# A change to a kernel

A Trainium2 kernel in raw Bass. Each change is traced through the code before it is run; then its result is given, and at the end why.

## The inputs

From the reference program:

~~~python
kernel_name = 'mk_gnn_preln_d2_gnn_r32_d9e01e'
~~~

The reference program's inputs, by name, type and shape:

~~~text
x: float32 [3125, 64]
src: int32 [103125]
dst: int32 [103125]
edge_attr_16: float32 [103125, 16]
edge_type_8: int32 [103125]
edge_weight1: float32 [103125, 1]
L0_gnn_weight: float32 [8, 64, 64]
L0_gnn_h_bias: float32 [64]
L0_gnn_loop_weight: float32 [64, 64]
L1_gnn_weights: float32 [5, 64, 128]
L1_gnn_biases: float32 [5, 64]
L1_gnn_edge_ws: float32 [5, 128, 16]
L1_gnn_edge_bs: float32 [5, 128]
L1_gnn_atts: float32 [5, 2, 128]
~~~

## The kernel

This version passes the check below. Parts that the changes do not touch are left out, as marked.

~~~python
from contextlib import ExitStack, contextmanager
import concourse.bass as bass
from concourse import mybir
ALU = mybir.AluOpType
ACT = mybir.ActivationFunctionType
AX = mybir.AxisListType.X
F32 = mybir.dt.float32
BF16 = mybir.dt.bfloat16
I32 = mybir.dt.int32
U16 = mybir.dt.uint16
P = 128
N, D = 3125, 64
NB = (N + P - 1) // P
NPAD = NB * P
NFULL = N // P
NREST = N - NFULL * P
E = 103125
R = 8
EF = 16
LAYERS, HEADS = 5, 2
NEG_SLOPE = 0.2
LN_EPS = 1e-5
BIG = 1e30
TE, KE = 125, 11
GE = E // (TE * KE)
BUF3 = 3
assert GE * TE * KE == E and GE % BUF3 == 0
G = 8
NG = 104
NT = NG * G
SL = NT * P
GS = G * P
assert NT >= (E + (P - 1) * NB) // P + 1
TURN = 26
NIT = NG // TURN
assert NIT * TURN == NG
NRB = G
TURNS = 4
W_PAY = EF + 4
UNITS = W_PAY // TURNS
ACC = 100
PER_BANK = 5
BANK = 512
NBANK = NB // PER_BANK
EA1 = EF + 1
LOOP = D + HEADS * EA1
XC = HEADS * D + 2 * HEADS
LB = 8
LH = LB // 2
PER_LAYER = 216
FILL_ROWS = SL // P // 16
SB = (NB + 3) // 4
HB = ((NB + 7) // 8, (NB + 3) // 8)
TC = (NT + P - 1) // P
CHUNKS = [(c, min(P, NT - c * P)) for c in range(TC)]
NODE_BATCHES = [(b, min(4, NB - b)) for b in range(0, NB, 4)]
class Order:
    def __init__(self, eng, sem):
        self.eng, self.sem, self.base, self.n = eng, sem, 0, 0
    def step(self, ins):
        self.n += 1
        ins.then_inc(self.sem, 1)
    def settle(self):
        self.eng.wait_ge(self.sem, self.base + self.n)
    def link(self, ins):
        self.step(ins)
        self.settle()
    @contextmanager
    def loop(self, count, per):
        base, n = self.base, self.n
        with self.eng.Fori(0, count) as i:
            self.base, self.n = base + n + i * per, 0
            yield i
            assert self.n == per, (self.n, per)
        self.base, self.n = base, n + count * per
def build_gnn(nc, x, src, dst, edge_attr_16, edge_type_8, edge_weight1, L0_gnn_weight, L0_gnn_h_bias,
              L0_gnn_loop_weight, L1_gnn_weights, L1_gnn_biases, L1_gnn_edge_ws, L1_gnn_edge_bs, L1_gnn_atts, out):
    def dram(name, shape, dt=F32):
        return nc.dram_tensor(name, shape, dt, kind="Internal").ap()
# ... lines 80 to 83 left out
    ce_dram = dram("ce_dram", [LAYERS, P, HEADS * NT])
# ... lines 85 to 89 left out
    with ExitStack() as ctx:
        def sb(name, shape, dt=F32, where=ctx):
            return where.enter_context(nc.sbuf_tensor(name, shape, dt))
        def sem(name):
            return ctx.enter_context(nc.semaphore(name))
        ps = ctx.enter_context(nc.psum_tensor("ps", [P, 8, BANK], F32))
        ident = sb("ident", [P, P])
        iota_row = sb("iota_row", [P, P])
        iota_col = sb("iota_col", [P, 1])
        ones = sb("ones", [P, P])
        zeros = sb("zeros", [P, BANK])
        gate = sb("gate", [P, 1], I32)
        gate2 = sb("gate2", [P, 1])
        gate_act = sb("gate_act", [P, 2])
        x_res = sb("x_res", [P, NB, D])
        h_sb = sb("h_sb", [P, NB, D])
# ... lines 106 to 109 left out
        lone = sb("lone", [P, NB])
        tile0 = sb("tile0", [P, NB])
        mean = sb("mean", [P, NB])
        var = sb("var", [P, NB])
        w_ext = sb("w_ext", [D, LAYERS, XC])
        edge_w = sb("edge_w", [HEADS * EA1, LAYERS, D])
        bias_out = sb("bias_out", [P, LAYERS, D])
        att_bias = sb("att_bias", [P, LAYERS, HEADS])
        with ExitStack() as prep:
            rows16 = sb("rows16", [GE, 2, KE * TE], U16, prep)
# ... lines 120 to 130 left out
            before = sb("before", [P, P], F32, prep)
# ... lines 132 to 155 left out
                same = sb("same", [TE, BUF3, KE, TE], BF16, stage)
        idx_stage = sb("idx_stage", [P, TURN * G], I32)
        ring = sb("ring", [P, TURN * G * P])
        ring0 = ring[:, 0:TURN * G * D].rearrange("p (t c) -> p t c", c=D)
        left_over = ring[:, TURN * G * D:]
        back_size = 2 * P * W_PAY
        back = left_over[0:NG, 0:back_size].rearrange("p (q c) -> p q c", q=2)
# ... lines 163 to 205 left out
        with ExitStack() as zero:
            node_terms = sb("node_terms", [P, NB, 4], F32, zero)
            loop_w = sb("loop_w", [P, NB, HEADS], F32, zero)
            s_src3 = sb("s_src3", [P, 3, HEADS, NB], BF16, zero)
            sj_part = sb("sj_part", [P, HEADS, LH * G], F32, zero)
            slot_vals = sb("slot_vals", [P, HEADS, NT], F32, zero)
            picked_n = sb("picked_n", [P, HEADS * NT], F32, zero)
            with ExitStack() as nodes:
                xt_sb = sb("xt_sb", [P, NB, HEADS * D], F32, nodes)
            filled = sb("filled", [P, GS, 4], F32, zero)
            with ExitStack() as stage:
                s_src = sb("s_src", [P, 2, HEADS, NB], F32, stage)
                hT_l = sb("hT_l", [D, NPAD], F32, stage)
            with ExitStack() as stage:
                lo_hot_n = sb("lo_hot_n", [P, LB, GS], BF16, stage)
                hi_hot_n = sb("hi_hot_n", [P, LB, G * NB], BF16, stage)
# ... lines 222 to 227 left out
                sums_in = sb("sums_in", [P, 2, G, ACC], F32, stage)
            with ExitStack() as stage:
                sums = sb("sums", [P, NB, ACC], F32, stage)
                sumsT = sb("sumsT", [HEADS * EA1, NPAD], F32, stage)
        loop_vals = picked_n[:].rearrange("p (h t) -> p h t", h=HEADS)
        sj_picked = picked_n[:, 0:LH * G * HEADS * NB].rearrange("p (q u h b) -> p q u h b", q=LH, u=G, h=HEADS)
        tmp_nodes = picked_n[:, 0:NB * D].rearrange("p (b d) -> p b d", d=D)
        scores, running, total = scores_all[:], run_total[:, 0], run_total[:, 1]
        consts_ready = sem("consts_ready")
        dve_steps = sem("dve_steps")
        act_steps = sem("act_steps")
        pe_steps = sem("pe_steps")
        pool_steps = sem("pool_steps")
        prep_over = sem("prep_over")
        slots_tiled = sem("slots_tiled")
        edges_in = sem("edges_in")
        x_in = sem("x_in")
        rows_out = sem("rows_out")
# ... lines 246 to 259 left out
        looked_up = sem("looked_up")
        pos_ready = sem("pos_ready")
        back_in = [sem(f"back_in{q}") for q in range(2)]
        back_used = sem("back_used")
        ea_out = [sem(f"ea_out{q}") for q in range(2)]
        staged = sem("staged")
        gathered = [sem(f"gathered{j}") for j in range(TURN)]
        sums_ready = sem("sums_ready")
        sums_used = sem("sums_used")
        hT_turned = sem("hT_turned")
        w0_in = sem("w0_in")
        h_ready = sem("h_ready")
        loop_done = sem("loop_done")
        acc_read = sem("acc_read")
        back_packed = sem("back_packed")
        back_turned = sem("back_turned")
        block_ready = sem("block_ready")
        row_cols_ready = sem("row_cols_ready")
        tiles_ready = sem("tiles_ready")
        tiles_iota = sem("tiles_iota")
        proj_done = sem("proj_done")
        tab0_out = sem("tab0_out")
        tab0_staged = sem("tab0_staged")
        off_ready = sem("off_ready")
        var_ready = sem("var_ready")
        std_ready = sem("std_ready")
        w1_in = sem("w1_in")
# ... lines 287 to 295 left out
        ce_filled = sem("ce_filled")
        ce_out = sem("ce_out")
        ce_in = sem("ce_in")
        xt_back = sem("xt_back")
        hT_ready = [sem(f"hT_ready{q}") for q in range(2)]
# ... lines 301 to 316 left out
        xt_copied = sem("xt_copied")
# ... lines 318 to 333 left out
        wturned = sem("wturned")
        wcopied = sem("wcopied")
        ea_in = [sem(f"ea_in{q}") for q in range(2)]
        sums_copied = sem("sums_copied")
        sums_turned = sem("sums_turned")
        sumsT_ready = sem("sumsT_ready")
        edge_out_done = sem("edge_out_done")
        out_done = sem("out_done")
        init_out = sem("init_out")
        payload_free = sem("payload_free")
        x_done = sem("x_done")
# ... lines 345 to 351 left out
        def by_tile(line):
            whole = (NT // P) * P * P
            return (line[0:whole].rearrange("(c t e) -> t c e", t=P, e=P),
                    line[whole:SL].rearrange("(t e) -> t e", e=P))
        def bank(b, rows, cols, start=0):
            return ps[0:rows, b, start:start + cols]
        def acc_all(c0, c1):
            return ps[:, 0:NBANK, 0:PER_BANK * ACC].rearrange("p k (b c) -> p k b c", c=ACC)[:, :, :, c0:c1]
        @block.gpsimd
        def _(pool):
            order = Order(pool, pool_steps)
            nc.gpsimd.iota(iota_row[:], [[1, P]], base=0, channel_multiplier=0,
                           allow_small_or_imprecise_dtypes=True)
            nc.gpsimd.iota(iota_col[:], [[1, 1]], base=0, channel_multiplier=1,
                           allow_small_or_imprecise_dtypes=True)
            nc.gpsimd.iota(spare_row[:], [[P, NB]], base=SL, channel_multiplier=1,
                           allow_small_or_imprecise_dtypes=True)
            nc.gpsimd.memset(ones[:], 1.0)
            nc.gpsimd.memset(ones16[:], 1.0)
            nc.gpsimd.memset(zeros[:], 0.0)
            nc.gpsimd.memset(zeros16[:], 0.0)
            order.step(nc.gpsimd.memset(gate[:], 0))
            nc.gpsimd.memset(empty_slots[:], 0.0)
            nc.gpsimd.memset(x_res[:, NFULL, :], 0.0).then_inc(consts_ready, 1)
            pool.wait_ge(init_out, 32)
            def arrived(semaphore, value):
                pool.wait_ge(semaphore, value)
                order.settle()
                order.step(nc.gpsimd.tensor_tensor(gate[:], gate[:], gate[:], ALU.add))
            with order.loop(GE // BUF3, BUF3) as i:
                for q in range(BUF3):
                    arrived(pos_ready, i * BUF3 + q + 1)
                    for k in range(KE):
                        pool.indirect_dma_start(
                            slots, bass.IndirectOffsetOnAxis(ap=pos[:, q, k:k + 1], axis=0),
                            payload[:, q, k * W_PAY:(k + 1) * W_PAY], None).then_inc(scat[q], 16)
            pool.wait_ge(prep_over, 1)
            nc.gpsimd.iota(iota_tile[:], [[1, G], [G, NG]], base=0, channel_multiplier=0,
                           allow_small_or_imprecise_dtypes=True).then_inc(tiles_iota, 1)
            def gather(table, ring_rows, it):
                for j in range(TURN):
                    arrived(staged, it * TURN + j + 1)
                    for t in range(j * G, (j + 1) * G):
                        pool.indirect_dma_start(
                            ring_rows[:, t, :], None, table,
                            bass.IndirectOffsetOnAxis(ap=idx_stage[:, t:t + 1], axis=0),
                        ).then_inc(gathered[j], 16)
            pool.wait_ge(tab0_out, 16 * (NB + 1))
            with order.loop(NIT, TURN) as i:
                gather(tab0_rows, ring0, i)
            with order.loop(LAYERS, 2 + NG) as l:
                arrived(fill_ready, l + 1)
                for b in range(NB):
                    pool.indirect_dma_start(
                        fill_dram, bass.IndirectOffsetOnAxis(ap=start_row[:, b:b + 1], axis=0),
                        node_terms[:, b, :], None).then_inc(fill_out, 16)
                arrived(tab1_out, l * 16 + 16)
                with order.loop(NIT, TURN) as i:
                    gather(tab1, ring_rows, (l + 1) * NIT + i)
        @block.sync
        def _(sp):
# ... lines 413 to 454 left out
            sp.wait_ge(w1_zeroed, 1)
            sp.dma_start(w_ext[:, :, 0:HEADS * D], L1_gnn_weights.rearrange("l i o -> i l o")).then_inc(w1_in, 16)
            sp.dma_start(edge_nat[:], L1_gnn_edge_ws.rearrange("l c f -> c l f")).then_inc(w1_in, 16)
            sp.dma_start(bias_out[:], L1_gnn_biases.rearrange("l c -> (l c)").partition_broadcast(P)).then_inc(w1_in, 16)
            with nc.allow_non_contiguous_dma(reason="small weights, turned"):
                sp.dma_start(edge_bias[:], L1_gnn_edge_bs.rearrange("l c -> c l")).then_inc(w1_in, 16)
                for h in range(HEADS):
                    for side in range(2):
                        sp.dma_start(att[h * D:(h + 1) * D, :, side * HEADS + h],
                                     L1_gnn_atts[:, h, side * D:(side + 1) * D].rearrange("l c -> c l")).then_inc(w1_in, 16)
                    for l in range(LAYERS):
                        sp.dma_start(edge_w[h * EA1:h * EA1 + EF, l, :],
                                     L1_gnn_edge_ws[l, h * D:(h + 1) * D, :].rearrange("c f -> f c")).then_inc(w1_in, 16)
                    sp.dma_start(edge_w[h * EA1 + EF:(h + 1) * EA1, :, :],
                                 L1_gnn_edge_bs[:, h * D:(h + 1) * D].unsqueeze(0)).then_inc(w1_in, 16)
            sp.wait_ge(edge_att_ready, 1)
            for k in range(G):
                sp.dma_start(edge_att8[k * EF:(k + 1) * EF, k, :], edge_att[:]).then_inc(edge_att8_in, 16)
            sp.wait_ge(keys_ready, 1)
            whole, left = by_tile(lo_dram)
# ... lines 475 to 479 left out
            def load_features(turns, i, j):
                sp.wait_ge(ea_used, turns * TURN + j + 1)
                sp.dma_start(ea_in_sb[:, j % 2, :],
                             ea_dram[:, bass.ds(i * (TURN * G * EF) + j * G * EF, G * EF)]).then_inc(ea_in[j % 2], 16)
# ... lines 484 to 495 left out
            with sp.Fori(0, LAYERS) as l:
                with sp.Fori(0, NG // LB) as i:
                    for q in range(LB // 2):
                        if q == 0:
                            sp.wait_ge(s_src_ready, l + 1)
                            sp.wait_ge(xt_copied, l * SB + SB)
                        sp.wait_ge(sj_read, l * NG + i * LB + 2 * q + 2)
                        pair = slice(2 * q, 2 * q + 2)
                        sp.dma_start(lo_hot_n[:, pair, :],
# ... lines 505 to 517 left out
        def _(pe):
# ... lines 519 to 575 left out
            def project(b):
                pe.wait_ge(block_ready, b + 1)
                nc.tensor.matmul(bank(7, P, R * D), hT_block[:], w_types[:],
                                 start=True, stop=True).then_inc(proj_done, 1)
# ... lines 580 to 583 left out
            def turn_lines(columns, b0, done):
                for c, rows in CHUNKS:
                    mm = nc.tensor.transpose(bank(b0 + c // 4, rows, P, (c % 4) * P), columns[:, c * P:c * P + rows], ident[:])
                mm.then_inc(done, 1)
            def turn_rows(columns, b0, done):
                for u in range(G):
                    mm = nc.tensor.transpose(bank(b0 + u // 4, NG, P, (u % 4) * P), columns[:, u * NG:(u + 1) * NG], ident[:])
                mm.then_inc(done, 1)
            def arrived(semaphore, value, b):
                pe.wait_ge(semaphore, value)
                nc.tensor.matmul(bank(b, P, 1), zeros[:, 0:P], zeros[:, 0:1], start=True, stop=True)
            columns_of = back.rearrange("g q (e w) -> g q w e", w=W_PAY)
            pe.wait_ge(prep_over, 1)
            with pe.Fori(0, NRB // 2) as i:
# ... lines 598 to 605 left out
            def zero_acc(waits):
                pe.wait_ge(acc_read, waits)
                for k in range(NBANK):
                    mm = nc.tensor.matmul(bank(k, P, PER_BANK * ACC), zeros[:, 0:P], zeros[:, 0:PER_BANK * ACC],
                                          start=True, stop=True)
                mm.then_inc(sums_used, 2)
            def edge_products(i, j):
                q = j % 2
                pe.wait_ge(ea_in[q], i * (8 * TURN) + (j // 2 + 1) * 16)
                nc.tensor.transpose(bank(5, P, P, q * P), ea_in_sb[:, q, :], ident[:]).then_inc(ea_back_turned, 1)
                arrived(ea_turned_ready, i * TURN + j + 1, 6)
                nc.tensor.matmul(bank(6, P, G * LAYERS * HEADS, q * P), ea_turned[:, q, :],
                                 edge_att8[:].rearrange("p k c -> p (k c)"), start=True, stop=True).then_inc(ce_done, 1)
            def add_up(onehot, sums_in, turn, i):
                for j in range(TURN):
                    q = j % 2
                    width = sums_in.shape[3]
                    if width == D:
                        edge_products(i, j)
                    _, offs = nc.values_load_multi_w_load_instructions(
                        tile_off[0:1, bass.ds(i * (TURN * G) + j * G, G)], engines=[mybir.EngineType.PE],
                        min_val=0, max_val=(NBANK - 1) * BANK + (PER_BANK - 1) * ACC)
                    pe.wait_ge(sums_ready, turn * TURN + j + 1)
                    for u in range(G):
                        mm = nc.tensor.matmul(
                            ps[:].rearrange("p k c -> p (k c)")[:, bass.ds(offs[u], width)],
                            onehot[:, q, u, :], sums_in[:, q, u, :],
                            start=False, stop=True, skip_group_check=True)
                    mm.then_inc(sums_used, 1)
# ... lines 635 to 655 left out
            pe.wait_ge(tiles_ready, 1)
            with pe.Fori(0, NIT) as i:
                add_up(onehot0, sums0, i, i)
            with pe.Fori(0, LAYERS) as l:
                arrived(h_ready, l + 2, 5)
                for n, (b0, nb) in enumerate(NODE_BATCHES):
                    if n >= 2:
                        arrived(hT_ready[n % 2], (l + 1) * HB[n % 2] + n // 2, 5 + n % 2)
                    for b in range(b0, b0 + nb):
                        mm = nc.tensor.transpose(bank(5 + n % 2, D, P, (b - b0) * P), h_sb[:, b, :], ident[:])
                    mm.then_inc(hT_turned, 1)
                for q in range(2):
                    arrived(hT_ready[q], (l + 2) * HB[q], 4)
                layer_w = w_ext[:, bass.ds(l, 1), :].rearrange("i o c -> i (o c)")
                for b in range(NB):
                    mm = nc.tensor.matmul(bank(4, P, 2 * HEADS, b * 2 * HEADS), hT_l[:, b * P:(b + 1) * P],
                                          layer_w[:, HEADS * D:XC], start=True, stop=True)
                mm.then_inc(at_done, 1)
                for n, (b0, nb) in enumerate(NODE_BATCHES):
                    if n >= 4:
# ... lines 676 to 690 left out
                                                      s_src3[:, k, :, :].rearrange("p h b -> p (h b)"),
                                                      start=(k == 0), stop=(k == 2))
                        mm.then_inc(sj_done, 1)
                arrived(vals_ready, l + 1, 0)
                for h in range(HEADS):
                    turn_rows(slot_vals[:, h, :], 2 * h, vals_turned)
                for r in range(5):
# ... lines 698 to 717 left out
                                     start=True, stop=True)
                with pe.Fori(0, NIT) as i:
                    add_up(onehot[:], sums_in[:], (l + 1) * NIT + i, i)
                for n in range(NB):
                    if n == 0:
                        arrived(sums_copied, l + 1, 5)
                    if n >= 8 and n % 4 == 0:
                        arrived(sumsT_ready, l * SB + n // 4 - 1, 5 + (n // 4) % 2)
                    mm = nc.tensor.transpose(bank(5 + (n // 4) % 2, HEADS * EA1, P, (n % 4) * P),
                                             sums[:, n, D:LOOP], ident[:])
                    if n % 4 == 3 or n == NB - 1:
                        mm.then_inc(sums_turned, 1)
                arrived(sumsT_ready, (l + 1) * SB, 0)
                for b in range(NB):
                    mm = nc.tensor.matmul(bank(b // 8, P, D, (b % 8) * D), sumsT[:, b * P:(b + 1) * P],
                                          edge_w[:, bass.ds(l, 1), :].rearrange("k o c -> k (o c)"),
                                          start=True, stop=True)
                mm.then_inc(edge_out_done, 1)
        @block.vector
        def _(dve):
            order = Order(dve, dve_steps)
            V = nc.vector
# ... lines 740 to 753 left out
            def layernorm(x_sums, h_out, centred, n):
                order.link(V.tensor_reduce(mean[:], x_sums[:], AX, ALU.add))
                order.link(V.tensor_scalar(mean[:], mean[:], -1.0 / D, None, ALU.mult))
                order.link(V.tensor_tensor(centred, x_sums[:], mean[:].unsqueeze(2).to_broadcast([P, NB, D]), ALU.add))
                order.link(V.tensor_tensor(h_out[:], centred, centred, ALU.mult))
                order.link(V.tensor_reduce(var[:], h_out[:], AX, ALU.add))
                V.tensor_scalar(var[:], var[:], 1.0 / D, LN_EPS, ALU.mult, ALU.add).then_inc(var_ready, 1)
                dve.wait_ge(std_ready, n)
                order.link(V.reciprocal(var[:], var[:]))
                order.link(V.tensor_tensor(centred, centred, var[:].unsqueeze(2).to_broadcast([P, NB, D]), ALU.mult))
                last = V.tensor_scalar(h_out[:], centred, 0.0, None, ALU.max)
                if n == 1:
                    last.then_inc(h_ready, 1)
                else:
                    order.link(last)
# ... lines 769 to 778 left out
            def edge_onehots(g, q):
                V.tensor_tensor(lo_hot[:, q, :, :], iota16[0:TE, :].unsqueeze(1).to_broadcast([TE, KE, P]),
                                edge_parts[:, 0, bass.ds(g, 1), :].rearrange("e o k -> e (o k)")
                                .unsqueeze(2).to_broadcast([TE, KE, P]), ALU.is_equal)
                return V.tensor_tensor(hi_hot[:, q, :, :], iota16[0:TE, 0:NB].unsqueeze(1).to_broadcast([TE, KE, NB]),
                                       edge_parts[:, 1, bass.ds(g, 1), :].rearrange("e o k -> e (o k)")
                                       .unsqueeze(2).to_broadcast([TE, KE, NB]), ALU.is_equal)
# ... lines 786 to 844 left out
            def add_bias(b):
                dve.wait_ge(proj_done, b + 1)
                dve.wait_ge(tab0_out, b * 16 + 16)
                V.tensor_tensor(tab0_sb[:].rearrange("p (r d) -> p r d", d=D),
                                bank(7, P, R * D).rearrange("p (r d) -> p r d", d=D),
                                bias_types[:].unsqueeze(1).to_broadcast([P, R, D]), ALU.add).then_inc(tab0_staged, 1)
# ... lines 851 to 903 left out
            dve.wait_ge(w1_turned, 1)
            V.tensor_copy(w_turned[:].rearrange("p l d -> p (l d)"), bank(5, P, LAYERS * D)).then_inc(w1_copied, 1)
            dve.wait_ge(w1_products, 1)
            V.tensor_copy(w_ext[:, :, HEADS * D:XC], bank(6, D, LAYERS * 2 * HEADS).rearrange("p (l c) -> p l c", l=LAYERS))
            V.tensor_copy(att_bias[:].rearrange("p l h -> p (l h)"), bank(6, P, LAYERS * HEADS, 64))
            V.tensor_copy(edge_att[:], bank(6, EF, LAYERS * HEADS, 32)).then_inc(edge_att_ready, 1)
            order.step(V.memset(keys[:], -1.0))
            order.link(V.tensor_scalar(hi_i[:], idx[:, 0:NT], 7, None, ALU.arith_shift_right))
# ... lines 912 to 969 left out
            order.link(V.tensor_copy(centred.rearrange("p (k b) d -> p k b d", b=PER_BANK), acc_all(0, D)))
            order.link(V.tensor_tensor(x_res[:], x_res[:], centred, ALU.add))
            layernorm(x_res, h_sb, centred, 2)
            dve.wait_ge(ce_out, 16)
            V.memset(gate2[:], 0.0).then_inc(sj_read, LB)
            def carry(columns, n, flags, backward, nothing, r, l):
                V.tensor_copy(carry_col[0:NG, 0:n], columns).then_inc(carry_cols, 1)
                dve.wait_ge(carry_turned, l * 5 + r + 1)
                rows = bank(7, n, NG)
                ops = (ALU.add, ALU.max) if nothing else (ALU.mult, ALU.add)
                if backward:
                    order.step(V.memset(carry_row[0:n, NG - 1:NG], nothing))
                    order.link(V.tensor_tensor_scan(carry_row[0:n, 0:NG - 1][:, ::-1], row_flags[0:n, flags, 1:NG][:, ::-1],
                                                    rows[:, 1:NG][:, ::-1], nothing, *ops))
                else:
                    order.step(V.memset(carry_row[0:n, 0:1], nothing))
                    order.link(V.tensor_tensor_scan(carry_row[0:n, 1:NG], row_flags[0:n, flags, 0:NG - 1],
                                                    rows[:, 0:NG - 1], nothing, *ops))
                V.memset(gate2[:], 0.0).then_inc(carry_rows, 1)
                dve.wait_ge(carry_back, l * 5 + r + 1)
                order.link(V.tensor_copy(carry_in[0:NG, 0:n], bank(7, NG, n, P)))
            def spread_back(values, spread, r, l):
                for h in range(HEADS):
                    order.step(V.tensor_tensor_scan(spread[:, h, ::-1], keep_back_neg[:, ::-1], values[:, h, ::-1], -BIG,
                                                    ALU.add, ALU.max))
                order.settle()
                carry(spread[:, :, 0], HEADS, 2, True, -BIG, r, l)
                for h in range(HEADS):
                    order.step(V.scalar_tensor_tensor(out=spread[:, h, :], in0=tail_neg[:], scalar=carry_in[0:NG, h:h + 1],
                                                      in1=spread[:, h, :], op0=ALU.add, op1=ALU.max))
                order.settle()
            with order.loop(LAYERS, PER_LAYER) as l:
                V.tensor_scalar(h_sb[:], h_sb[:], 0.0, None, ALU.max).then_inc(h_ready, 1)
                for n, (b0, nb) in enumerate(NODE_BATCHES):
                    if n % 2 == 0:
                        dve.wait_ge(hT_turned, (l + 1) * SB + n + 1)
                        V.tensor_copy(hT_l[:, b0 * P:(b0 + nb) * P], bank(5, D, nb * P)).then_inc(hT_ready[0], 1)
                dve.wait_ge(at_done, l + 1)
                at = bank(4, P, NB * 2 * HEADS).rearrange("p (b c) -> p b c", b=NB)
                at_dst, at_src = at[:, :, 0:HEADS], at[:, :, HEADS:]
# ... lines 1010 to 1122 left out
                dve.wait_ge(sums_used, (l + 1) * NG + NG + 2)
                order.link(V.tensor_copy(sums[:].rearrange("p (k b) c -> p k b c", b=PER_BANK), acc_all(0, ACC)))
                dve.wait_ge(xt_back, l * 16 + 16)
                weight_sums = sums[:, :, D:LOOP].rearrange("p b (h f) -> p b h f", h=HEADS)[:, :, :, EF]
                no_edges = lone[:].unsqueeze(2).to_broadcast([P, NB, HEADS])
                V.tensor_tensor(weight_sums, weight_sums, no_edges, ALU.add).then_inc(sums_copied, 1)
                order.link(V.tensor_tensor(loop_w[:], sums[:, :, LOOP:ACC], no_edges, ALU.add))
                for h in range(HEADS):
                    order.link(V.tensor_tensor(tmp_nodes, xt_sb[:, :, h * D:(h + 1) * D],
                                               loop_w[:, :, h:h + 1].to_broadcast([P, NB, D]), ALU.mult))
                    order.link(V.tensor_tensor(sums[:, :, 0:D], sums[:, :, 0:D], tmp_nodes, ALU.add))
                dve.wait_ge(edge_out_done, l + 1)
                order.link(V.tensor_tensor(tmp_nodes, ps[:].rearrange("p k c -> p (k c)")[:, 0:NB * D]
                                           .rearrange("p (b d) -> p b d", d=D), sums[:, :, 0:D], ALU.add))
                order.link(V.scalar_tensor_tensor(out=h_sb[:], in0=tmp_nodes, scalar=1.0 / HEADS,
                                                  in1=bias_out[:, bass.ds(l, 1), :].to_broadcast([P, NB, D]),
                                                  op0=ALU.mult, op1=ALU.add))
            V.tensor_tensor(x_res[:], x_res[:], h_sb[:], ALU.add).then_inc(x_done, 1)
        @block.scalar
        def _(act):
            order = Order(act, act_steps)
# ... lines 1144 to 1146 left out
            def free_payload(i, q):
                act.wait_ge(payload_free, i * BUF3 + q + BUF3)
                act.wait_ge(scat[q], i * (16 * KE) + 16 * KE)
                nc.scalar.copy(gate_act[:, 1:2], gate_act[:, 0:1]).then_inc(payload_free, 1)
            def store_table(b):
                act.wait_ge(tab0_staged, b + 1)
                act.dma_start(tab0_blocks[bass.ds(b, 1)].rearrange("o p c -> (o p) c"), tab0_sb[:]).then_inc(tab0_out, 16)
# ... lines 1154 to 1175 left out
            act.dma_start(ce_dram.rearrange("l p c -> p l c"),
                          ce_sb.rearrange("p (l h) t -> p l (h t)", h=HEADS)).then_inc(ce_out, 16)
            act.wait_ge(var_ready, 2)
            nc.scalar.activation(var[:], var[:], ACT.Sqrt).then_inc(std_ready, 1)
            def arrived(semaphore, value):
                act.wait_ge(semaphore, value)
                order.settle()
                order.step(nc.scalar.copy(gate_act[:, 1:2], gate_act[:, 0:1]))
            with order.loop(LAYERS, 1) as l:
                for n, (b0, nb) in enumerate(NODE_BATCHES):
                    if n % 2 == 1:
                        act.wait_ge(hT_turned, (l + 1) * SB + n + 1)
                        nc.scalar.copy(hT_l[:, b0 * P:(b0 + nb) * P], bank(6, D, nb * P)).then_inc(hT_ready[1], 1)
                act.dma_start(slot_vals[:].rearrange("p h t -> p (h t)"),
                              ce_dram[bass.ds(l, 1)].rearrange("o p c -> (o p) c")).then_inc(ce_in, 16)
                for n, (b0, nb) in enumerate(NODE_BATCHES):
                    act.wait_ge(xt_done, l * SB + n + 1)
                    nc.scalar.copy(xt_sb[:, b0:b0 + nb, :].rearrange("p b c -> p (b c)"),
                                   bank(n % 4, P, nb * HEADS * D)).then_inc(xt_copied, 1)
                act.wait_ge(xt_copied, l * SB + SB)
                act.dma_start(tab1.rearrange("(b p) c -> p b c", p=P), xt_sb[:]).then_inc(tab1_out, 16)
                act.wait_ge(fill_out, l * (16 * NB) + 16 * NB)
                act.wait_ge(tab1_out, l * 16 + 16)
# ... lines 1199 to 1205 left out
                for h in range(HEADS):
                    act.wait_ge(loops_turned, l * HEADS + h + 1)
                    nc.scalar.copy(loop_vals[:, h, :].rearrange("p (k c) -> p k c", k=2),
                                   ps[:, 4 + 2 * h:6 + 2 * h, 0:NT // 2]).then_inc(loops_copied, 1)
                act.dma_start(xt_sb[:], tab1.rearrange("(b p) c -> p b c", p=P)).then_inc(xt_back, 16)
                for n, (b0, nb) in enumerate(NODE_BATCHES):
                    act.wait_ge(sums_turned, l * SB + n + 1)
                    nc.scalar.copy(sumsT[:, b0 * P:(b0 + nb) * P],
                                   bank(5 + n % 2, HEADS * EA1, nb * P)).then_inc(sumsT_ready, 1)
_OUTS = [((N, D), "float32")]
_INS = ["x", "src", "dst", "edge_attr_16", "edge_type_8", "edge_weight1", "L0_gnn_weight", "L0_gnn_h_bias",
        "L0_gnn_loop_weight", "L1_gnn_weights", "L1_gnn_biases", "L1_gnn_edge_ws", "L1_gnn_edge_bs", "L1_gnn_atts"]
def kernel(**inputs):
# ... lines 1219 to 1224 left out
    for name in _INS:
        a = _np.ascontiguousarray(inputs[name])
        arrays[f"in_{name}_dram"] = a
        args.append(nc.dram_tensor(f"in_{name}_dram", a.shape, _mybir.dt.from_np(a.dtype), kind="ExternalInput").ap())
    for i, (shape, dtype) in enumerate(_OUTS):
        dt = _mybir.dt.from_np(_np.dtype(dtype))
        args.append(nc.dram_tensor(f"out_{i}_dram", shape, dt, kind="ExternalOutput").ap())
# ... lines 1232 to 1235 left out
~~~

## The check

Each version is built for the chip and then run in the instruction-level simulator with its race detector on. The run must end, and the outputs must be finite and agree with the reference within bounds. A version can fail by a data race, a semaphore race, a deadlock, NaN or inf, wrong values, a read of memory that it has not written, or a refusal by the build. The simulator fills memory that was never written with NaN and refuses most reads of bytes that still belong to an earlier tile.

## Change 1, to the kernel above

~~~diff
--- before.py
+++ after.py
@@ -47,7 +47,7 @@
 XC = HEADS * D + 2 * HEADS
 LB = 8
 LH = LB // 2
-PER_LAYER = 216
+PER_LAYER = 226
 FILL_ROWS = SL // P // 16
 SB = (NB + 3) // 4
 HB = ((NB + 7) // 8, (NB + 3) // 8)
@@ -112,8 +112,8 @@
         mean = sb("mean", [P, NB])
         var = sb("var", [P, NB])
         w_ext = sb("w_ext", [D, LAYERS, XC])
-        edge_w = sb("edge_w", [HEADS * EA1, LAYERS, D])
-        bias_out = sb("bias_out", [P, LAYERS, D])
+        w_out = sb("w_out", [LOOP + 1, LAYERS, D])
+        w_out_l = sb("w_out_l", [LOOP + 1, D])
         att_bias = sb("att_bias", [P, LAYERS, HEADS])
         with ExitStack() as prep:
             rows16 = sb("rows16", [GE, 2, KE * TE], U16, prep)
@@ -156,6 +156,8 @@
                 same = sb("same", [TE, BUF3, KE, TE], BF16, stage)
         idx_stage = sb("idx_stage", [P, TURN * G], I32)
         ring = sb("ring", [P, TURN * G * P])
+        hT_l = ring[0:D, 0:NPAD]
+        sumsT = ring[0:LOOP + 1, NPAD:2 * NPAD]
         ring0 = ring[:, 0:TURN * G * D].rearrange("p (t c) -> p t c", c=D)
         left_over = ring[:, TURN * G * D:]
         back_size = 2 * P * W_PAY
@@ -215,7 +217,6 @@
             filled = sb("filled", [P, GS, 4], F32, zero)
             with ExitStack() as stage:
                 s_src = sb("s_src", [P, 2, HEADS, NB], F32, stage)
-                hT_l = sb("hT_l", [D, NPAD], F32, stage)
             with ExitStack() as stage:
                 lo_hot_n = sb("lo_hot_n", [P, LB, GS], BF16, stage)
                 hi_hot_n = sb("hi_hot_n", [P, LB, G * NB], BF16, stage)
@@ -228,10 +229,9 @@
                 sums_in = sb("sums_in", [P, 2, G, ACC], F32, stage)
             with ExitStack() as stage:
                 sums = sb("sums", [P, NB, ACC], F32, stage)
-                sumsT = sb("sumsT", [HEADS * EA1, NPAD], F32, stage)
         loop_vals = picked_n[:].rearrange("p (h t) -> p h t", h=HEADS)
         sj_picked = picked_n[:, 0:LH * G * HEADS * NB].rearrange("p (q u h b) -> p q u h b", q=LH, u=G, h=HEADS)
-        tmp_nodes = picked_n[:, 0:NB * D].rearrange("p (b d) -> p b d", d=D)
+        loop_messages = picked_n[:, 0:2 * 4 * HEADS * D].rearrange("p (q b h d) -> p q b h d", q=2, h=HEADS, d=D)
         scores, running, total = scores_all[:], run_total[:, 0], run_total[:, 1]
         consts_ready = sem("consts_ready")
         dve_steps = sem("dve_steps")
@@ -334,10 +334,12 @@
         wturned = sem("wturned")
         wcopied = sem("wcopied")
         ea_in = [sem(f"ea_in{q}") for q in range(2)]
-        sums_copied = sem("sums_copied")
         sums_turned = sem("sums_turned")
         sumsT_ready = sem("sumsT_ready")
-        edge_out_done = sem("edge_out_done")
+        sums_full = sem("sums_full")
+        hT_done = sem("hT_done")
+        outT_done = sem("outT_done")
+        last_done = sem("last_done")
         out_done = sem("out_done")
         init_out = sem("init_out")
         payload_free = sem("payload_free")
@@ -455,7 +457,7 @@
             sp.wait_ge(w1_zeroed, 1)
             sp.dma_start(w_ext[:, :, 0:HEADS * D], L1_gnn_weights.rearrange("l i o -> i l o")).then_inc(w1_in, 16)
             sp.dma_start(edge_nat[:], L1_gnn_edge_ws.rearrange("l c f -> c l f")).then_inc(w1_in, 16)
-            sp.dma_start(bias_out[:], L1_gnn_biases.rearrange("l c -> (l c)").partition_broadcast(P)).then_inc(w1_in, 16)
+            sp.dma_start(w_out[LOOP:LOOP + 1, :, :], L1_gnn_biases.unsqueeze(0)).then_inc(w1_in, 16)
             with nc.allow_non_contiguous_dma(reason="small weights, turned"):
                 sp.dma_start(edge_bias[:], L1_gnn_edge_bs.rearrange("l c -> c l")).then_inc(w1_in, 16)
                 for h in range(HEADS):
@@ -463,9 +465,9 @@
                         sp.dma_start(att[h * D:(h + 1) * D, :, side * HEADS + h],
                                      L1_gnn_atts[:, h, side * D:(side + 1) * D].rearrange("l c -> c l")).then_inc(w1_in, 16)
                     for l in range(LAYERS):
-                        sp.dma_start(edge_w[h * EA1:h * EA1 + EF, l, :],
+                        sp.dma_start(w_out[D + h * EA1:D + h * EA1 + EF, l, :],
                                      L1_gnn_edge_ws[l, h * D:(h + 1) * D, :].rearrange("c f -> f c")).then_inc(w1_in, 16)
-                    sp.dma_start(edge_w[h * EA1 + EF:(h + 1) * EA1, :, :],
+                    sp.dma_start(w_out[D + h * EA1 + EF:D + (h + 1) * EA1, :, :],
                                  L1_gnn_edge_bs[:, h * D:(h + 1) * D].unsqueeze(0)).then_inc(w1_in, 16)
             sp.wait_ge(edge_att_ready, 1)
             for k in range(G):
@@ -498,7 +500,6 @@
                     for q in range(LB // 2):
                         if q == 0:
                             sp.wait_ge(s_src_ready, l + 1)
-                            sp.wait_ge(xt_copied, l * SB + SB)
                         sp.wait_ge(sj_read, l * NG + i * LB + 2 * q + 2)
                         pair = slice(2 * q, 2 * q + 2)
                         sp.dma_start(lo_hot_n[:, pair, :],
@@ -656,20 +657,21 @@
             pe.wait_ge(tiles_ready, 1)
             with pe.Fori(0, NIT) as i:
                 add_up(onehot0, sums0, i, i)
+            pe.wait_ge(h_ready, 2)
+            for n, (b0, nb) in enumerate(NODE_BATCHES):
+                if n >= 2:
+                    pe.wait_ge(hT_done, n - 1)
+                for b in range(b0, b0 + nb):
+                    mm = nc.tensor.transpose(bank(5 + n % 2, D, P, (b - b0) * P), h_sb[:, b, :], ident[:])
+                mm.then_inc(hT_turned, 1)
+            pe.wait_ge(hT_done, 2)
             with pe.Fori(0, LAYERS) as l:
-                arrived(h_ready, l + 2, 5)
+                layer_w = w_ext[:, bass.ds(l, 1), :].rearrange("i o c -> i (o c)")
                 for n, (b0, nb) in enumerate(NODE_BATCHES):
-                    if n >= 2:
-                        arrived(hT_ready[n % 2], (l + 1) * HB[n % 2] + n // 2, 5 + n % 2)
+                    arrived(hT_done, l * SB + n + 1, 4)
                     for b in range(b0, b0 + nb):
-                        mm = nc.tensor.transpose(bank(5 + n % 2, D, P, (b - b0) * P), h_sb[:, b, :], ident[:])
-                    mm.then_inc(hT_turned, 1)
-                for q in range(2):
-                    arrived(hT_ready[q], (l + 2) * HB[q], 4)
-                layer_w = w_ext[:, bass.ds(l, 1), :].rearrange("i o c -> i (o c)")
-                for b in range(NB):
-                    mm = nc.tensor.matmul(bank(4, P, 2 * HEADS, b * 2 * HEADS), hT_l[:, b * P:(b + 1) * P],
-                                          layer_w[:, HEADS * D:XC], start=True, stop=True)
+                        mm = nc.tensor.matmul(bank(4, P, 2 * HEADS, b * 2 * HEADS), hT_l[:, b * P:(b + 1) * P],
+                                              layer_w[:, HEADS * D:XC], start=True, stop=True)
                 mm.then_inc(at_done, 1)
                 for n, (b0, nb) in enumerate(NODE_BATCHES):
                     if n >= 4:
@@ -718,21 +720,28 @@
                                      start=True, stop=True)
                 with pe.Fori(0, NIT) as i:
                     add_up(onehot[:], sums_in[:], (l + 1) * NIT + i, i)
-                for n in range(NB):
-                    if n == 0:
-                        arrived(sums_copied, l + 1, 5)
-                    if n >= 8 and n % 4 == 0:
-                        arrived(sumsT_ready, l * SB + n // 4 - 1, 5 + (n // 4) % 2)
-                    mm = nc.tensor.transpose(bank(5 + (n // 4) % 2, HEADS * EA1, P, (n % 4) * P),
-                                             sums[:, n, D:LOOP], ident[:])
-                    if n % 4 == 3 or n == NB - 1:
+                for n in range(SB + 1):
+                    if n < SB:
+                        b0, nb = NODE_BATCHES[n]
+                        if n >= 2:
+                            pe.wait_ge(sumsT_ready, l * SB + n - 1)
+                        arrived(sums_full, l * SB + n + 1, 5 + n % 2)
+                        for b in range(b0, b0 + nb):
+                            mm = nc.tensor.transpose(bank(5 + n % 2, LOOP + 1, P, (b - b0) * P),
+                                                     sums[:, b, 0:LOOP + 1], ident[:])
                         mm.then_inc(sums_turned, 1)
-                arrived(sumsT_ready, (l + 1) * SB, 0)
-                for b in range(NB):
-                    mm = nc.tensor.matmul(bank(b // 8, P, D, (b % 8) * D), sumsT[:, b * P:(b + 1) * P],
-                                          edge_w[:, bass.ds(l, 1), :].rearrange("k o c -> k (o c)"),
-                                          start=True, stop=True)
-                mm.then_inc(edge_out_done, 1)
+                    if n > 0:
+                        b0, nb = NODE_BATCHES[n - 1]
+                        if n > 4:
+                            pe.wait_ge(hT_done, (l + 1) * SB + n - 4)
+                        arrived(sumsT_ready, l * SB + n, (n - 1) % 4)
+                        nc.tensor.matmul(bank((n - 1) % 4, D, nb * P), w_out_l[:], sumsT[:, b0 * P:(b0 + nb) * P],
+                                         start=True, stop=True).then_inc(outT_done, 1)
+            pe.wait_ge(hT_done, (LAYERS + 1) * SB)
+            for b in range(NB):
+                mm = nc.tensor.matmul(bank(b // 8, P, D, (b % 8) * D), sumsT[:, b * P:(b + 1) * P],
+                                      w_out[:, LAYERS - 1, :], start=True, stop=True)
+            mm.then_inc(last_done, 1)
         @block.vector
         def _(dve):
             order = Order(dve, dve_steps)
@@ -905,6 +914,9 @@
             V.tensor_copy(w_turned[:].rearrange("p l d -> p (l d)"), bank(5, P, LAYERS * D)).then_inc(w1_copied, 1)
             dve.wait_ge(w1_products, 1)
             V.tensor_copy(w_ext[:, :, HEADS * D:XC], bank(6, D, LAYERS * 2 * HEADS).rearrange("p (l c) -> p l c", l=LAYERS))
+            V.tensor_scalar(w_out[0:D, :, :], ident[0:D, 0:D].unsqueeze(1).to_broadcast([D, LAYERS, D]),
+                            1.0 / HEADS, None, ALU.mult)
+            V.tensor_scalar(w_out[D:LOOP, :, :], w_out[D:LOOP, :, :], 1.0 / HEADS, None, ALU.mult)
             V.tensor_copy(att_bias[:].rearrange("p l h -> p (l h)"), bank(6, P, LAYERS * HEADS, 64))
             V.tensor_copy(edge_att[:], bank(6, EF, LAYERS * HEADS, 32)).then_inc(edge_att_ready, 1)
             order.step(V.memset(keys[:], -1.0))
@@ -970,6 +982,11 @@
             order.link(V.tensor_copy(centred.rearrange("p (k b) d -> p k b d", b=PER_BANK), acc_all(0, D)))
             order.link(V.tensor_tensor(x_res[:], x_res[:], centred, ALU.add))
             layernorm(x_res, h_sb, centred, 2)
+            last = V.memset(gate2[:], 0.0)
+            last.then_inc(h_ready, 1)
+            for n, (b0, nb) in enumerate(NODE_BATCHES):
+                dve.wait_ge(hT_turned, SB + n + 1)
+                V.tensor_copy(hT_l[:, b0 * P:(b0 + nb) * P], bank(5 + n % 2, D, nb * P)).then_inc(hT_done, 1)
             dve.wait_ge(ce_out, 16)
             V.memset(gate2[:], 0.0).then_inc(sj_read, LB)
             def carry(columns, n, flags, backward, nothing, r, l):
@@ -999,11 +1016,6 @@
                                                       in1=spread[:, h, :], op0=ALU.add, op1=ALU.max))
                 order.settle()
             with order.loop(LAYERS, PER_LAYER) as l:
-                V.tensor_scalar(h_sb[:], h_sb[:], 0.0, None, ALU.max).then_inc(h_ready, 1)
-                for n, (b0, nb) in enumerate(NODE_BATCHES):
-                    if n % 2 == 0:
-                        dve.wait_ge(hT_turned, (l + 1) * SB + n + 1)
-                        V.tensor_copy(hT_l[:, b0 * P:(b0 + nb) * P], bank(5, D, nb * P)).then_inc(hT_ready[0], 1)
                 dve.wait_ge(at_done, l + 1)
                 at = bank(4, P, NB * 2 * HEADS).rearrange("p (b c) -> p b c", b=NB)
                 at_dst, at_src = at[:, :, 0:HEADS], at[:, :, HEADS:]
@@ -1123,21 +1135,26 @@
                 dve.wait_ge(sums_used, (l + 1) * NG + NG + 2)
                 order.link(V.tensor_copy(sums[:].rearrange("p (k b) c -> p k b c", b=PER_BANK), acc_all(0, ACC)))
                 dve.wait_ge(xt_back, l * 16 + 16)
+                no_edges = lone[:].unsqueeze(2).to_broadcast([P, NB, HEADS])
+                order.step(V.tensor_tensor(loop_w[:], sums[:, :, LOOP:ACC], no_edges, ALU.add))
                 weight_sums = sums[:, :, D:LOOP].rearrange("p b (h f) -> p b h f", h=HEADS)[:, :, :, EF]
-                no_edges = lone[:].unsqueeze(2).to_broadcast([P, NB, HEADS])
-                V.tensor_tensor(weight_sums, weight_sums, no_edges, ALU.add).then_inc(sums_copied, 1)
-                order.link(V.tensor_tensor(loop_w[:], sums[:, :, LOOP:ACC], no_edges, ALU.add))
-                for h in range(HEADS):
-                    order.link(V.tensor_tensor(tmp_nodes, xt_sb[:, :, h * D:(h + 1) * D],
-                                               loop_w[:, :, h:h + 1].to_broadcast([P, NB, D]), ALU.mult))
-                    order.link(V.tensor_tensor(sums[:, :, 0:D], sums[:, :, 0:D], tmp_nodes, ALU.add))
-                dve.wait_ge(edge_out_done, l + 1)
-                order.link(V.tensor_tensor(tmp_nodes, ps[:].rearrange("p k c -> p (k c)")[:, 0:NB * D]
-                                           .rearrange("p (b d) -> p b d", d=D), sums[:, :, 0:D], ALU.add))
-                order.link(V.scalar_tensor_tensor(out=h_sb[:], in0=tmp_nodes, scalar=1.0 / HEADS,
-                                                  in1=bias_out[:, bass.ds(l, 1), :].to_broadcast([P, NB, D]),
-                                                  op0=ALU.mult, op1=ALU.add))
-            V.tensor_tensor(x_res[:], x_res[:], h_sb[:], ALU.add).then_inc(x_done, 1)
+                order.link(V.tensor_tensor(weight_sums, weight_sums, no_edges, ALU.add))
+                order.link(V.memset(sums[:, :, LOOP:LOOP + 1], 1.0))
+                for n, (b0, nb) in enumerate(NODE_BATCHES):
+                    blocks = slice(b0, b0 + nb)
+                    message = loop_messages[:, n % 2, 0:nb]
+                    order.link(V.tensor_tensor(message, xt_sb[:, blocks, :].rearrange("p b (h d) -> p b h d", h=HEADS),
+                                               loop_w[:, blocks, :].unsqueeze(3).to_broadcast([P, nb, HEADS, D]), ALU.mult))
+                    order.link(V.tensor_tensor(sums[:, blocks, 0:D], sums[:, blocks, 0:D], message[:, :, 0, :], ALU.add))
+                    last = V.tensor_tensor(sums[:, blocks, 0:D], sums[:, blocks, 0:D], message[:, :, 1, :], ALU.add)
+                    last.then_inc(sums_full, 1)
+                for n, (b0, nb) in enumerate(NODE_BATCHES):
+                    dve.wait_ge(outT_done, l * SB + n + 1)
+                    V.tensor_scalar(hT_l[:, b0 * P:(b0 + nb) * P], bank(n % 4, D, nb * P), 0.0, None,
+                                    ALU.max).then_inc(hT_done, 1)
+            dve.wait_ge(last_done, 1)
+            V.tensor_tensor(x_res[:].rearrange("p b d -> p (b d)"), x_res[:].rearrange("p b d -> p (b d)"),
+                            ps[:].rearrange("p k c -> p (k c)")[:, 0:NB * D], ALU.add).then_inc(x_done, 1)
         @block.scalar
         def _(act):
             order = Order(act, act_steps)
@@ -1183,15 +1200,13 @@
                 order.step(nc.scalar.copy(gate_act[:, 1:2], gate_act[:, 0:1]))
             with order.loop(LAYERS, 1) as l:
                 for n, (b0, nb) in enumerate(NODE_BATCHES):
-                    if n % 2 == 1:
-                        act.wait_ge(hT_turned, (l + 1) * SB + n + 1)
-                        nc.scalar.copy(hT_l[:, b0 * P:(b0 + nb) * P], bank(6, D, nb * P)).then_inc(hT_ready[1], 1)
-                act.dma_start(slot_vals[:].rearrange("p h t -> p (h t)"),
-                              ce_dram[bass.ds(l, 1)].rearrange("o p c -> (o p) c")).then_inc(ce_in, 16)
-                for n, (b0, nb) in enumerate(NODE_BATCHES):
                     act.wait_ge(xt_done, l * SB + n + 1)
                     nc.scalar.copy(xt_sb[:, b0:b0 + nb, :].rearrange("p b c -> p (b c)"),
                                    bank(n % 4, P, nb * HEADS * D)).then_inc(xt_copied, 1)
+                    if n == 0:
+                        act.dma_start(slot_vals[:].rearrange("p h t -> p (h t)"),
+                                      ce_dram[bass.ds(l, 1)].rearrange("o p c -> (o p) c")).then_inc(ce_in, 16)
+                nc.scalar.copy(w_out_l[:], w_out[:, bass.ds(l, 1), :].rearrange("k o c -> k (o c)"))
                 act.wait_ge(xt_copied, l * SB + SB)
                 act.dma_start(tab1.rearrange("(b p) c -> p b c", p=P), xt_sb[:]).then_inc(tab1_out, 16)
                 act.wait_ge(fill_out, l * (16 * NB) + 16 * NB)
@@ -1211,7 +1226,7 @@
                 for n, (b0, nb) in enumerate(NODE_BATCHES):
                     act.wait_ge(sums_turned, l * SB + n + 1)
                     nc.scalar.copy(sumsT[:, b0 * P:(b0 + nb) * P],
-                                   bank(5 + n % 2, HEADS * EA1, nb * P)).then_inc(sumsT_ready, 1)
+                                   bank(5 + n % 2, LOOP + 1, nb * P)).then_inc(sumsT_ready, 1)
 _OUTS = [((N, D), "float32")]
 _INS = ["x", "src", "dst", "edge_attr_16", "edge_type_8", "edge_weight1", "L0_gnn_weight", "L0_gnn_h_bias",
         "L0_gnn_loop_weight", "L1_gnn_weights", "L1_gnn_biases", "L1_gnn_edge_ws", "L1_gnn_edge_bs", "L1_gnn_atts"]
~~~

### Trace

1. The hunks, in order.
- `PER_LAYER` goes from 216 to 226.
- `edge_w` and `bias_out` become `w_out` and `w_out_l`.
- `hT_l` and `sumsT` become views of `ring`.
- `tmp_nodes` becomes `loop_messages`.
- Semaphores `sums_full`, `hT_done`, `outT_done` and `last_done` are added; `sums_copied` and `edge_out_done` go.
- SP: weight DMAs are retargeted and one `xt_copied` wait is removed.
- PE: first transposes leave the loop (banks 5, 6); the `at` matmuls (bank 4) wait per batch; output matmuls use banks 0 to 3; a last product is added.
- DVE: `w_out` scaling, `hT_l` copies ahead of `ce_out`, and a new layer tail.
- ACT: hT copies go, the `slot_vals` DMA moves, `w_out_l` is copied, and the `sumsT` height changes.

2. Does `PER_LAYER` match? The old tail has copy 1, `loop_w` 1, heads 4, last two 2, so 8. The new tail has copy, `loop_w`, `weight_sums` and memset, so 4, plus 7 batches times 2, so 18. The difference is 10, and 216 + 10 = 226. The loop assertion holds.

3. Are the `w_out` rows right? LOOP = 64 + 34 = 98, so there are 99 rows. DVE writes rows 0 to 63 as half the identity and scales rows 64 to 97 by 0.5. Row 98 gets the bias by DMA, unscaled. Engine starts are 0 and 64, one quadrant boundary each. The `w1_in` increments are equal in number. DVE scales after `w1_products`; the PE wait on `w1_in` is in left-out lines. ACT copies `w_out_l` after `var_ready` 2, which DVE increments later than the scaling. The weights stand on the printed lines.

4. Does the `ring` alias collide? `hT_l` takes columns 0 to 3199 and `sumsT` 3200 to 6399 of 26624. `back` starts at 26*8*64 = 13312, so it is clear. Gathers of layer l start after `arrived(tab1_out, l*16+16)`. That DMA follows all `xt_copied`, hence all `xt_done`, hence the last PE read of `hT_l`. At the layer's end DVE waits for the last `sums_used`, so every `sums_in` was built and consumed before `sums_full` leads to a `sumsT` write. Hidden views of `ring` cannot be judged; the printed ones do not collide.

5. Is the removed SP wait needed? It kept `lo_hot_n` off the old `hT_l` in the same stage space. `xt_sb` (12800 bytes) is overlaid by `filled` (16384 bytes), below the stage. `s_src` is still covered by `s_src_ready`, and the previous `sums` by PE order before `at_done`. Nothing printed still needs the wait.

6. Do the first transposes balance? For n=0 and 1 they go to banks 5 and 6 at once. n=2 waits `hT_done` 1, and n=6 waits 5. DVE waits `hT_turned` 7+1 to 7+7 and leaves `hT_done` at 7. In layer 0 the `at` waits are 1 to 7, in layer 2 they are 15 to 21, and in layer 4 they are 29 to 35. The tail brings 14 after layer 0 and 42 after layer 4, which is `(LAYERS + 1) * SB`. No deadlock appears here.

7. What does the gate in the `at` loop write? The line is `arrived(hT_done, l * SB + n + 1, 4)`. Its body issues a matmul of `zeros` into `bank(b, P, 1)` with `start=True`, so bank 4, column 0, all 128 partitions. The Trainium skill's PSUM page says a first matmul overwrites the elements it names. At n=0 the gate writes column 0, then blocks 0 to 3 write columns 0 to 15; block 0 owns columns 0 to 3. At n=1 the gate runs again and sets column 0 to zero; blocks 4 to 7 write columns 16 to 31. At n=3 and at n=6 the same happens, and block 24 writes only columns 96 to 99. Nothing rewrites column 0 afterwards, and PE matmuls complete in program order. The old code ran these bank 4 gates before all 25 matmuls.

8. Who reads column 0? DVE waits `at_done`, then `at_dst = at[:, :, 0:HEADS]`. Block 0, head 0 is that column. So nodes 0 to 127 have a destination term of zero for head 0 in each of 5 layers. Could it cancel in the softmax? `NEG_SLOPE = 0.2` indicates a leaky ReLU on the summed score, which is nonlinear, so a shift of the sum does not simply cancel. The score lines themselves are left out. The result is finite but altered, and it spreads to later layers.

9. Does the output stage share that defect? `arrived(sums_full, ..., 5 + n % 2)` comes before its batch's transposes. `arrived(sumsT_ready, ..., (n-1) % 4)` comes before one matmul covering the column. Bank 0 is reused at n=5 after `hT_done` (l+1)*7+1, the DVE read of batch 0. Those gates are harmless.

10. Does the `slot_vals` load keep its order after the `ce_dram` store? Formerly DVE waited `ce_out` before the loop's `h_ready` increment, which led through PE to ACT. Now `h_ready` 2 and the `hT_done` increments precede `dve.wait_ge(ce_out, 16)`. ACT reaches its load after `xt_done` 1, a chain that passes no printed `ce_out` wait. Both DMAs issue from ACT, and the skill's DMA page says the same queue does not order a read after a write. This is a second fault: layernorm and the transposes usually give the 4.3 MB store time, but no semaphore does. A detector that checks this pair would report it earlier than the comparison.

11. Does the tail order its operands? `loop_w` reads columns 98 and 99 before the memset to 1.0, because the following link settles both. `loop_messages` alternates two slots, and the links between separate reuse. The final matmuls wait `hT_done` 42, so banks 0 to 3 are free, and `last_done` gates DVE.

12. Weighing: the zeroed column in bank 4 happens on every schedule and leaves finite, wrong attention scores. The unordered `ce_dram` pair is real but depends on timing and on how same-queue DMAs are judged. The forecast is wrong values, with a data race as the main rival and a small chance that the bounds absorb the error.

Verdict before the run: it gives wrong values (chance of passing: 10 in 100).

### Result

The version failed with a data race.

~~~text
RaceCondition: Single-core race (core 0)
READ(ce_dram) without proper synchronization with prior op WRITE(ce_dram) that updates ce_out to 16, but this READ only waited on ce_out >= 0. Both are SDMA packets (numbered per (queue, engine) ring, over the whole run, in the order their producers registered them): prior is packets on HWDGE queue of Activation (qActDynamicHW) engines 0,1,2,3,4,5,6,7,8,9,10,11,12,13,14,15 (#241 on engine 0); current is packets on HWDGE queue of Activation (qActDynamicHW) engines 0,1,2,3,4,5,6,7,8,9,10,11,12,13,14,15 (#242 on engine 0): same ring (engine 0), but no packet from #241 up to (not including) #242 c [cut]
Prior Instruction I-13810 : ACT DMACopy wait:S[ce_filled]>=1 out=[dt.float32@ce_dram_set:[[1664, 128], [212992, 5], [1, 1664]]] in=[dt.float32@ring_set+13312:[[26624, 128], [1664, 5], [1, 1664]]] queue=qActDynamicHW mode=Copy oob_is_err=True cce_op=AluOpType.bypass single_packet=False ant_dge_precooked=True  update:S[ce_out]+=16
Current Instruction I-13828 : ACT DMACopy out=[dt.float32@slot_vals_set:[[1664, 128], [1, 1664]], R64[Activation_bcreg0_lo:Activation_bcreg0_hi]] in=[dt.float32@ce_dram_set:R[Activation_tmp_13826][[1664, 128], [1, 1664]], R64[Activation_bcreg0_lo:Activation_bcreg0_hi]] queue=qActDynamicHW mode=Copy oob_is_err=True cce_op=AluOpType.bypass single_packet=False ant_dge_precooked=True  update:S[ce_in]+=16
~~~

## Trying a fix

Step 10 found it: I-13810 stores `ce_dram` as #241 and raises `ce_out` to 16; I-13828 reads it as #242, having waited on `ce_out` >= 0. The ring sentence is cut. The patch also mends the column of steps 7 and 8, which this stop hid.

~~~diff
--- before.py
+++ after.py
@@ -591,7 +591,7 @@
                     mm = nc.tensor.transpose(bank(b0 + u // 4, NG, P, (u % 4) * P), columns[:, u * NG:(u + 1) * NG], ident[:])
                 mm.then_inc(done, 1)
-            def arrived(semaphore, value, b):
+            def arrived(semaphore, value, b, column=0):
                 pe.wait_ge(semaphore, value)
-                nc.tensor.matmul(bank(b, P, 1), zeros[:, 0:P], zeros[:, 0:1], start=True, stop=True)
+                nc.tensor.matmul(bank(b, P, 1, column), zeros[:, 0:P], zeros[:, 0:1], start=True, stop=True)
             columns_of = back.rearrange("g q (e w) -> g q w e", w=W_PAY)
             pe.wait_ge(prep_over, 1)
@@ -669,5 +669,5 @@
                 layer_w = w_ext[:, bass.ds(l, 1), :].rearrange("i o c -> i (o c)")
                 for n, (b0, nb) in enumerate(NODE_BATCHES):
-                    arrived(hT_done, l * SB + n + 1, 4)
+                    arrived(hT_done, l * SB + n + 1, 4, NB * 2 * HEADS)
                     for b in range(b0, b0 + nb):
                         mm = nc.tensor.matmul(bank(4, P, 2 * HEADS, b * 2 * HEADS), hT_l[:, b * P:(b + 1) * P],
@@ -1195,4 +1195,5 @@
             act.wait_ge(var_ready, 2)
             nc.scalar.activation(var[:], var[:], ACT.Sqrt).then_inc(std_ready, 1)
+            act.wait_ge(ce_out, 16)
             def arrived(semaphore, value):
                 act.wait_ge(semaphore, value)
~~~

The ACT wait for 16 puts every load of `slot_vals` behind the whole store; the store needs nothing that ACT issues later, so no deadlock follows. The gate now writes column 100 of bank 4, just past the 25 blocks of 4, so block 0 keeps its scores. No count or space changes. The remaining risk is a further hidden fault in `ring`, `w_out` or the stage space that the removed SP wait guarded, resting on left-out lines. Chance of passing: 80 in 100.

The patched version failed with a data race.

~~~text
PsumBankConflict: PSUM bank conflict (core 0): PE WRITE(ps) and the earlier Activation READ(ps) both use PSUM bank 0, partitions 0-31, and nothing orders them: the earlier instruction is Activation instruction #327 and engine PE is only synchronized with Activation instructions through #325. Two engines may not access one 2048-byte PSUM bank within the same 32-partition quadrant at the same time, reads included and whether or not their bytes overlap (here partitions 0-127 on Activation and 0-127 on PE): the bank is one single-ported RAM per partition and the hardware does not arbitrate. On trn2 the NEFF runs to completion and NRT reports TRAINIUM_NC_ERROR_TYPE_PSUM_COLLISION (NRT_EXEC_COMPLETED_WITH_ERR, code 1004), a colliding read can return corrupted data and a colliding Activation or DVE write is mostly dropped; measured for every pairing of a PE write, an Activation read or write and a DVE read or write in one block, clean across quadrants and across banks. Order the two with a semaphore wait, or put them on different banks. (neuron-cc's scheduler fences such pairs, in a pass co
~~~

### A second try, on top of the first

The first fault is gone: the run no longer stops at `ce_dram`, and a fault it hid now shows. PE writes bank 0 while synchronized with Activation through #325 only; the earlier reader is #327. The message is cut after that. Feature batches use `bank(n % 4, ...)`, so bank 0 is read by copies 0 and 4 of `xt_copied`. PE's left-out wait at n >= 4 likely asks for n - 3 copies, so at n = 6 it knows copy 2; copy 4 comes two instructions later, as #327 after #325. The next PE write to bank 0 is likely the gate `arrived(vals_ready, l + 1, 0)`, behind the `sj_done` products, which are fed by SP's one-hot loads. The change removed `sp.wait_ge(xt_copied, l * SB + SB)`, which carried all seven copies along that path; step 5 judged only its SBUF side. The repair restores that line, since the PE lines there are left out.

~~~diff
--- before.py
+++ after.py
@@ -501,4 +501,5 @@
                         if q == 0:
                             sp.wait_ge(s_src_ready, l + 1)
+                            sp.wait_ge(xt_copied, l * SB + SB)
                         sp.wait_ge(sj_read, l * NG + i * LB + 2 * q + 2)
                         pair = slice(2 * q, 2 * q + 2)
~~~

SP again issues the loads only after the seventh copy, as in the passing version, so a PE write behind them follows #327. The seven copies need only `hT_done` and PE's feature products, neither of which needs these loads, so no deadlock arises; no count changes. The rest of the layer tail has not been reached by a run, and the left-out PE waits could hide another bank or `ring` conflict. The match of numbers makes a pass likely. Chance of passing: 82 in 100.

The patched version passed the check.

The pass confirms that the three edits together remove both reported faults; it proves none alone, the bank 4 column included, and the patched version was not run on a chip. Restoring the SP wait cures the bank 0 pair but over-orders: the one-hot loads again wait for all seven copies, an overlap the change had allowed. The second try rests on left-out lines: PE's own wait on the copies is not shown. A PE wait for all seven copies, ahead of the first such write, would order the pair without holding the loads back. `arrived(vals_ready, l + 1, 0)` is printed and writes bank 0.

## Why change 1 failed

Before the change, DVE ran `dve.wait_ge(ce_out, 16)`, then incremented `h_ready` in the loop. PE's `arrived(h_ready, l + 2, 5)` led to `hT_turned`, ACT waited for that, and only then issued the load.

The deciding rule is in the Trainium skill's DMA page: a shared engine or queue does not order a read after an earlier write; only the full completion increment does.

For the second fault the skill's PSUM page gives the rule: two engines may not be in one bank and quadrant at once, reads included. A wait that orders SBUF bytes may therefore also be what keeps a bank safe.

A chip has the same hazard and may load stale `ce_dram` bytes. Whether the intervening work usually hides it is not run.

The trace in hindsight. Step 12 went wrong. Step 10 had the exact pair and path, but it was called something that "depends on timing and on how same-queue DMAs are judged". The missing wait holds on every schedule, and the check judges order during the run, whereas wrong values need the final comparison. Step 10's remark that other work "usually" gives the store time had no calculation.

Step 7's second fault stands in the code: the bank 4 gate zeroes column 0 at n=1 to 6. Its effect on the output is not run, since the one failing run that had it, the first, stopped at a race. The patched version lacks it: the gate writes column `NB * 2 * HEADS`, just beyond the 100 `at` columns.

Step 5 closed too early with "Nothing printed still needs the wait". It weighed SBUF space alone, and the first try kept that reading. With the first race gone, the run reported bank 0, and restoring SP's `xt_copied` wait brought the pass. Some lines of the chain from that wait to PE are left out, so its path is likely rather than shown.

To carry over. When a change moves an increment ahead of a wait or removes a handshake, list every pair of accesses that the old chain ordered indirectly, in DRAM and SBUF by their bytes and in PSUM by bank and quadrant. Here the checker reported a write and a read of one DRAM buffer, with no completion wait between them, as a race even on one queue, and then a bank shared by PE and ACT, both before any comparison of values.
